# A change to a kernel

A Trainium2 kernel in raw Bass. Each change is traced through the code before it is run; then its result is given, and at the end why.

## The inputs

From the reference program:

~~~python
kernel_name = 'mk_conv_seq_d4_conv_nchw192_r4_7481a6'
~~~

The reference program's inputs, by name, type and shape:

~~~text
x: float32 [16, 48, 16, 16]
L0_conv_en_g: float32 [48]
L0_conv_en_b: float32 [48]
L0_conv_n1_g: float32 [6, 48]
L0_conv_n1_b: float32 [6, 48]
L0_conv_qkv_w: float32 [6, 144, 48]
L0_conv_qkv_b: float32 [6, 144]
L0_conv_proj_w: float32 [6, 48, 48]
L0_conv_proj_b: float32 [6, 48]
L0_conv_rpb: float32 [6, 225, 6]
L0_conv_n2_g: float32 [6, 48]
L0_conv_n2_b: float32 [6, 48]
L0_conv_fc1_w: float32 [6, 192, 48]
L0_conv_fc1_b: float32 [6, 192]
L0_conv_fc2_w: float32 [6, 48, 192]
L0_conv_fc2_b: float32 [6, 48]
L0_conv_fn_g: float32 [48]
L0_conv_fn_b: float32 [48]
L0_conv_conv_w: float32 [48, 48, 3, 3]
L1_conv_norm1_g: float32 [48]
L1_conv_norm1_b: float32 [48]
L1_conv_w_sed: float32 [16, 48, 48]
L1_conv_proj_w: float32 [48, 48]
L1_conv_proj_b: float32 [48]
L1_conv_norm2_g: float32 [48]
L1_conv_norm2_b: float32 [48]
L1_conv_fc1_w: float32 [48, 192]
L1_conv_fc1_b: float32 [192]
L1_conv_fc2_w: float32 [192, 48]
L1_conv_fc2_b: float32 [48]
L2_conv_w1: float32 [12, 48]
L2_conv_gamma: float32 [12]
L2_conv_beta: float32 [12]
L2_conv_running_mean: float32 [12]
L2_conv_running_var: float32 [12]
L2_conv_w2: float32 [432, 12]
L2_conv_b2: float32 [432]
L2_conv_bias: float32 [48]
L3_conv_W_in: float32 [96, 48]
L3_conv_W_dw: float32 [96, 1, 3, 3]
L3_conv_b_dw: float32 [96]
L3_conv_W_xd: float32 [16, 96]
L3_conv_W_w: float32 [1152, 16]
L3_conv_W_l: float32 [384, 16]
L3_conv_W_u: float32 [384, 16]
L3_conv_W_d: float32 [384, 16]
L3_conv_w_m: float32 [4]
L3_conv_grn_gamma: float32 [96]
L3_conv_grn_beta: float32 [96]
L3_conv_ln_w: float32 [96]
L3_conv_ln_b: float32 [96]
L3_conv_W_out: float32 [48, 96]
~~~

## The kernel

This version passes the check below. Parts that the changes do not touch are left out, as marked.

~~~python
import numpy as np
from contextlib import ExitStack
import concourse.bass as bass
from concourse import mybir
from concourse.alu_op_type import AluOpType as ALU
F32 = mybir.dt.float32
BF16 = mybir.dt.bfloat16
ACT = mybir.ActivationFunctionType
AX = mybir.AxisListType
B, C, IMG = 16, 48, 16
HEADS, HD, BLOCKS, MLP = 6, 8, 6, 192
# ... lines 12 to 17 stand in the diff
HP = HEADS // 2
VW = 2 * HD
VO = SC // HD + HEADS
PADW = IMG + 2
EPS, GATE_EPS = 1e-5, 1e-7
# ... lines 23 to 25 left out
WIN = 113
KA = C + 1
# ... lines 28 to 31 left out
V_PROJ, V_FC1, V_FC2, V_GB, V_F1B, V_PB, V_B2 = (int(n) for n in np.cumsum([0, 96, 2 * 192, 96, 4, 2, 48]))
L1_COLS = V_B2 + 48
DIN, HB = 96, 8 * 256
ROW = 18 * 16
Q_XD, Q_OUT, Q_ONE, Q_BDW, Q_LN, Q_GRN, Q_WM, Q_MASK = (int(n) for n in np.cumsum([0, 128, 48, 96, 1, 2, 2, 4]))
# ... lines 37 to 45 left out
def build(nc, x_tok, wpack, rpb_raw, mask_in, ident_in, ident2_in, en_in, fn_in,
          conv_in, sed_in, sign_in, l1_in, l2_in,
          front_in, taps_in, gates_in, l3_in, spread_in, out):
    with ExitStack() as ctx:
# ... lines 50 to 56 left out
        def l0(name, shape, dt=F32):
            return l0_memory.enter_context(nc.sbuf_tensor(name, shape, dt))
        def sem(name):
            return ctx.enter_context(nc.semaphore(name))
# ... lines 61 to 66 left out
        ident = sb("ident", [128, 128])
# ... lines 68 to 75 left out
        neg_half8 = sb("neg_half8", [128, 16])
# ... lines 77 to 80 left out
        ypad = l01("ypad", [64 + C, B, PADW, PADW])
        conv_w = l01("conv_w", [64 + C, 6, 64])
        signs = l01("signs", [96, 128])
# ... lines 84 to 90 stand in the diff
        wmean = l0("wmean", [128, 9])
# ... lines 92 to 99 stand in the diff
        for s in range(2):
            t = Step()
            t.za, t.zb = l0(f"za{s}", [128, TILES, 64]), l0(f"zb{s}", [128, TILES, 64])
            t.sqa, t.sqb = l0(f"sqa{s}", [128, TILES, C + 1]), l0(f"sqb{s}", [128, TILES, C + 1])
            t.sta, t.stb = l0(f"sta{s}", [128, 2, TILES]), l0(f"stb{s}", [128, 2, TILES])
            t.xa, t.xb = l0(f"xa{s}", [128, 256]), l0(f"xb{s}", [128, 256])
            t.q = l0(f"q{s}", [120, 256])
            t.k = l0(f"k{s}", [120, 3, 256])
            t.mx = l0(f"mx{s}", [128, 2, 2, HEADS])
            t.d = l0(f"d{s}", [128, 4, HEADS, N])
            t.pt = l0(f"pt{s}", [128, 4, HP, 128])
            t.v = l0(f"v{s}", [128, 4, 2, HP * VO])
# ... lines 112 to 117 left out
        y2 = l1("y2", [128, 16, 256])
        x1 = l1("wx", [128, 32, C])
        xc1, sq1, z1 = l1("wxc", [128, 32, C]), l1("wsq", [128, 32, C]), l1("wz", [128, 32, C])
        st1 = l1("st1", [128, 4, 4, 8])
# ... lines 122 to 155 left out
        ld_ident, ld_const, ld_en, ld_mask = sem("ld_ident"), sem("ld_const"), sem("ld_en"), sem("ld_mask")
        ld_x, ld_w, ld_rpb = sems("ld_x", CHUNKS), sems("ld_w", BLOCKS), sems("ld_rpb", BLOCKS)
# ... lines 158 to 164 stand in the diff
        pe_wT, pe_qk, pe_v, pe_S, pe_PT = sem("pe_wT"), sem("pe_qk"), sem("pe_v"), sems("pe_S", 2), sems("pe_PT", 2)
        pe_O, pe_oT, pe_proj, pe_zT, pe_f1a, pe_f1b, pe_f2, pe_fin = (sem(n) for n in (
            "pe_O", "pe_oT", "pe_proj", "pe_zT", "pe_f1a", "pe_f1b", "pe_f2", "pe_fin"))
        xa_ready, xb_in, q_ready, k_ready, v_ready = (sem(n) for n in (
            "xa_ready", "xb_in", "q_ready", "k_ready", "v_ready"))
        mx_ready, d_ready, p_ready, pt_ready = sems("mx_ready", 2), sems("d_ready", 2), sems("p_ready", 2), sems("pt_ready", 2)
        rd_ready, on_ready, o_ready, x1_ready, x2_ready = (sem(n) for n in (
            "rd_ready", "on_ready", "o_ready", "x1_ready", "x2_ready"))
        g1_made, g2_made = sem("g1_made"), sem("g2_made")
        y_act, y_dve = sem("y_act"), sem("y_dve")
        stored = sem("stored")
        ld_sed, sed_ready, ld_late, conv_ready, late_set = (sem(n) for n in (
            "ld_sed", "sed_ready", "ld_late", "conv_ready", "late_set"))
        conv_done, back_done = sem("conv_done"), sem("back_done")
        act_maps, dve_maps = sem("act_maps"), sem("dve_maps")
        var_ready, rstd_ready, norm_ready, zT_done, xs_ready, bias_added = (sem(n) for n in (
            "var_ready", "rstd_ready", "norm_ready", "zT_done", "xs_ready", "bias_added"))
        dve_step, sed_done, h_ready, proj1_done, fc1_done, g1_ready, fc2_done, x1_final = (sem(n) for n in (
            "dve_step", "sed_done", "h_ready", "proj1_done", "fc1_done", "g1_ready", "fc2_done", "x1_final"))
        x2T_done, pooled_ready, t_done, t_ready, wt_done, bn_ready, a_ready = (sem(n) for n in (
# ... lines 185 to 198 left out
        def live(n):
            return 0 <= n < SLOTS
# ... lines 201 to 209 left out
        def sum_columns(t, r):
            v = t.v[64 * r:64 * r + 64, :, :, SC // HD + r:]
            return bass.AP(v.tensor, v.offset, [v.ap[0], [HP * VO, 8], [VO + 2, HP], [1, 1]])
        def chunk(t, n):
            return t[:, 8 * n:8 * n + 8, :]
        B8 = [t[:, i, :] for t in (*sc_bank, hid_bank, y_bank, z_bank) for i in range(t.shape[1])]
# ... lines 216 to 221 left out
        def _(sp):
# ... lines 223 to 241 left out
            for dst, src in ((conv_w[:], conv_in), (l1w[:], l1_in), (l2w[:], l2_in), (front_w[:], front_in),
                             (taps_w[:], taps_in), (l3w[:], l3_in), (spread[:], spread_in)):
                sp.dma_start(dst, src).then_inc(ld_late, 16)
# ... lines 245 to 247 left out
            sp.wait_ge(y_act, CHUNKS)
            sp.wait_ge(y_dve, CHUNKS)
# ... lines 250 to 257 left out
        def _(pool):
            pool.memset(neg_half[:], -0.5).then_inc(set_ln, 1)
            for sq in (sqe, sqf, st[0].sqa, st[1].sqa, st[0].sqb, st[1].sqb):
                pool.memset(sq[:, :, C:C + 1], EPS).then_inc(set_ln, 1)
            for t in st:
                for z in (t.za, t.zb):
                    pool.memset(z[:, :, C:C + 1], 1.0).then_inc(set_ln, 1)
# ... lines 265 to 312 stand in the diff
            sw = sed_w[0:96, :].rearrange("p (k e) -> p k e", e=C)
            pool.tensor_tensor(sw, sw, signs[:].unsqueeze(2).to_broadcast([96, 128, C]), ALU.mult).then_inc(sed_ready, 1)
            pool.wait_ge(y_act, CHUNKS)
            pool.wait_ge(y_dve, CHUNKS)
            pool.wait_ge(ld_late, 16 * 7)
            pool.memset(neg_half8[:], -0.5).then_inc(late_set, 1)
# ... lines 319 to 321 left out
            pool.memset(a2[:], 0.0).then_inc(late_set, 1)
            pool.wait_ge(late_set, 5)
# ... lines 324 to 332 stand in the diff
            pool.wait_ge(bn_ready, 1)
            pool.tensor_tensor(bn_var, bn_var, neg_half8[0:64, 0:1],
                               ALU.pow).then_inc(bn_ready, 1)
            pool.wait_ge(x1_final, 4)
            for half in a3:
                pool.memset(half[:], 0.0).then_inc(late_set, 1)
            pool.wait_ge(late_set, 7)
            for e in range(4):
                pool.wait_ge(a_ready, 8 * e + 8)
                for shift in range(2):
                    src = a2[64:64 + C, 2 * e:2 * e + 2, shift:PADW, :]
                    dst = a3[1][64 * shift:64 * shift + C, 2 * e:2 * e + 2, 0:PADW - shift, :]
                    if e or shift:
                        pool.wait_ge(maps_copied[1], 2 * e + shift)
                    pool.tensor_copy(dst, src).then_inc(maps_copied[1], 1)
# ... lines 348 to 384 left out
                    accumulate(y[:], gsum[u % 2][:], y_added)
            tail_rstd(1)
# ... lines 387 to 422 stand in the diff
                dve.tensor_reduce(wmean[:], w, AX.X, ALU.add).then_inc(centred, 1)
                dve.wait_ge(centred, 2 * b + 1)
                dve.scalar_tensor_tensor(w, wmean[:].unsqueeze(2).to_broadcast([128, 9, C]), -1.0 / C, w,
                                         ALU.mult, ALU.add).then_inc(centred, 1)
            def squares_a(n):
                if not live(n):
# ... lines 429 to 435 stand in the diff
            def variance_a(n):
                if live(n):
                    t = st[n % 2]
                    dve.wait_ge(sq1_done, n + 1)
                    dve.tensor_reduce(t.sta[:, 0], t.sqa[:], AX.X, ALU.add).then_inc(var1, 1)
            def normal_a(n):
                if not live(n):
                    return
                t, x = st[n % 2], x_all[:, n % CHUNKS]
                dve.wait_ge(rstd1, n + 1)
# ... lines 446 to 451 left out
                for half in range(2):
                    rows = slice(64 * half, 64 * half + 64)
# ... lines 454 to 466 left out
            def take_v(n):
# ... lines 468 to 473 left out
                for b in range(2):
                    src = y_ps[64 * b:64 * b + 64, 0:4 * C].rearrange("p (q h c) -> p q h c", q=4, h=HP)
# ... lines 476 to 516 left out
            def add_proj(n):
# ... lines 518 to 525 left out
                for half in range(2):
                    rows = slice(64 * half, 64 * half + 64)
# ... lines 528 to 540 left out
            def normal_b(n):
                if live(n):
                    t, x = st[n % 2], x_all[:, n % CHUNKS]
                    dve.wait_ge(rstd2, n + 1)
# ... lines 545 to 548 left out
            def add_mlp(n):
                if live(n):
                    x = x_all[:, n % CHUNKS]
                    dve.wait_ge(pe_f2, n + 1)
                    dve.tensor_tensor(x, z_ps[:, 0:4 * C].rearrange("p (t c) -> p t c", c=C), x, ALU.add).then_inc(x2_ready, 1)
            def final_stats(c):
                x = x_all[:, c]
                dve.wait_ge(x2_ready, SLOTS - CHUNKS + c + 1)
                dve.scalar_tensor_tensor(sqf[:, :, 0:C], x, 1.0 / C, x, ALU.mult, ALU.mult).then_inc(sqf_done, 1)
                dve.wait_ge(sqf_done, c + 1)
                if c:
                    dve.wait_ge(rstdf, c)
                dve.tensor_reduce(stf[:, 0], sqf[:], AX.X, ALU.add).then_inc(varf, 1)
            def final_normal(c):
                dve.wait_ge(rstdf, c + 1)
                if c >= 4:
# ... lines 565 to 577 stand in the diff
                dve.wait_ge(hi_done, b + 1)
                dve.tensor_tensor(rpb_sb[:, cols], rpb_sb[:, cols], bias_hm[0:64, cols], ALU.subtract).then_inc(rest_done, 1)
            def table_low(b):
                w = SC * (1 + b % 2)
                dve.wait_ge(mid_done, b + 1)
                for u in range(1 + b % 2):
                    low = bias_lm[0:64, L_OFF[b] + w * u:L_OFF[b] + w * (u + 1)]
# ... lines 585 to 606 stand in the diff
                maxima(k - 2, 1)
# ... lines 608 to 624 stand in the diff
                if k % CHUNKS == 2 and k // CHUNKS < BLOCKS - 1:
# ... lines 626 to 638 stand in the diff
            def step(op):
# ... lines 640 to 668 stand in the diff
                dve.wait_ge(done, n + 1)
                dve.wait_ge(bias_added, 4 * k + n + 1)
# ... lines 671 to 677 stand in the diff
                cols = graw[:, g * 4 * DIN:(g + 1) * 4 * DIN].rearrange("p (d c) -> p d c", d=4)
                step(dve.tensor_tensor(cols, cols, l3w[:, Q_WM:Q_WM + 4].unsqueeze(2).to_broadcast([128, 4, DIN]), ALU.mult))
            for k in range(3):
                step(dve.tensor_copy(gpart[k][:], graw[:]))
                if k < 2:
                    step(dve.tensor_tensor(graw[:], graw[:], gpart[k][:], ALU.subtract))
            step(dve.tensor_scalar(gates_w[:], gpart[0][:], l3w[:, Q_MASK:Q_MASK + 1], None, ALU.mult))
# ... lines 685 to 691 stand in the diff
                dve.wait_ge(x2T_done, k + 1)
                dve.tensor_copy(x2_rows(k), B8[(4 + k) % 8][0:C, :].rearrange("p (i y x) -> p y x i", i=4, x=4)).then_inc(dve_maps, 1)
            dve.wait_ge(act_maps, 6)
            dve.wait_ge(dve_maps, 6)
            dve.tensor_reduce(pooled[:], x2[:, :, :, 1:1 + IMG], AX.XY, ALU.add).then_inc(pooled_ready, 1)
            dve.wait_ge(bn_ready, 2)
            bn = [l2w[0:64, U_BN + k:U_BN + k + 1] for k in range(4)]
            step(dve.tensor_tensor(bn[0], bn[0], bn[3], ALU.mult))
            dve.wait_ge(t_done, 1)
            step(dve.tensor_scalar(t2[:, 0], B8[4][0:64, 0:8], 1.0 / 256, bn[2], ALU.mult, ALU.subtract))
            step(dve.tensor_scalar(t2[:, 1], t2[:, 0], bn[0], bn[1], ALU.mult, ALU.add))
# ... lines 703 to 706 left out
            for j0 in range(0, 8, 2):
                for n, tap in enumerate((3, 0, 1, 2)):
                    for j in (j0, j0 + 1):
                        if tap == 3:
                            dve.tensor_scalar(a2[:, j, 1:17, 1:17], x2[:, j, :, 0:16], wt2[:, 3, j:j + 1],
                                              l2w[0:112, U_BIAS:U_BIAS + 1], ALU.mult, ALU.add).then_inc(a_ready, 1)
# ... lines 713 to 730 left out
            def rows(ap, s, half):
# ... lines 732 to 845 left out
        def _(act):
            def affine_a(n):
# ... lines 848 to 856 left out
                act.activation(t.xa[0:WIN], y_ps[0:WIN, 0:256], ACT.Identity, scale=w[0:WIN, W_GB:W_GB + 1],
                               bias=w[0:WIN, W_GB + 1:W_GB + 2]).then_inc(xa_ready, 1)
            def affine_b(n):
                if live(n):
# ... lines 861 to 865 left out
                    act.activation(t.xb[0:WIN], y_ps[0:WIN, 0:256], ACT.Identity, scale=w[0:WIN, W_GB + 2:W_GB + 3],
                                   bias=w[0:WIN, W_GB + 3:W_GB + 4]).then_inc(xb_in, 1)
            def take_q(n):
                if live(n):
# ... lines 870 to 872 left out
                    act.activation(st[n % 2].q[:], hid_bank[0:120, 0, 0:256], ACT.Copy, scale=HD ** -0.5).then_inc(q_ready, 1)
# ... lines 874 to 878 left out
            def take_PT(n, u):
                if live(n):
# ... lines 881 to 883 left out
                    act.activation(st[n % 2].pt[:, u::2].rearrange("p v h n -> p v (h n)"), sc_bank[u][:, :, 0:SC],
                                   ACT.Copy).then_inc(pt_ready[u], 1)
            def gelu(n):
                if live(n):
                    t = st[n % 2]
# ... lines 889 to 892 left out
                    act.wait_ge(pe_f1b, n + 1)
# ... lines 894 to 904 stand in the diff
                act.wait_ge(ld_rpb[b], 16)
                act.activation(bias_hm[0:64, cols], rpb_sb[:, cols], ACT.Copy).then_inc(hi_done, 1)
            def table_middle(b):
# ... lines 908 to 910 left out
                act.activation(bias_hm[64:128, T_OFF[b]:T_OFF[b] + w], rest, ACT.Copy)
                for u in range(1 + b % 2):
                    op = act.activation(bias_lm[0:64, L_OFF[b] + w * u:L_OFF[b] + w * (u + 1)], rest, ACT.Copy)
# ... lines 914 to 917 left out
            for k in range(SLOTS + 3):
                take_PT(k - 2, 0)
# ... lines 920 to 925 stand in the diff
                affine_a(k)
                if k % CHUNKS == 1 and k // CHUNKS < BLOCKS - 1:
# ... lines 928 to 952 stand in the diff
                               B8[iy][0:96, :].rearrange("p (j y x) -> p j y x", j=2, x=4), ACT.Gelu).then_inc(h_ready, 1)
            for n in range(4):
                act.wait_ge(zT_done, 4 + n + 1)
                affine(xs[:, 2 * n:2 * n + 2, :].rearrange("p a k -> p (a k)"), B8[n][0:96, :], V_GB + 2)
            for t in range(4):
                for u in range(4):
                    act.wait_ge(fc1_done, 4 * t + u + 1)
                    act.activation(g1[:, u, 512 * t:512 * (t + 1)], B8[4 + u][0:96, :], ACT.Gelu,
                                   bias=l1w[0:96, V_F1B + u % 2:V_F1B + u % 2 + 1]).then_inc(g1_ready, 1)
            act.wait_ge(late_set, 5)
            for k in (0, 2, 4, 6):
                act.wait_ge(x2T_done, k + 1)
                act.activation(x2_rows(k), B8[(4 + k) % 8][0:C, :].rearrange("p (i y x) -> p y x i", i=4, x=4), ACT.Copy).then_inc(act_maps, 1)
# ... lines 966 to 984 left out
            def take_x3(e):
                act.wait_ge(x3_done, e + 1)
                for b in range(2):
                    src = B8[(3, 6)[e % 2] if e < 4 else 6 + e % 2][0:DIN, 256 * b:256 * (b + 1)]
# ... lines 989 to 991 left out
                    for dst, order in ((straight, "p (y n s) -> p y n s"), (crossed, "p (n s y) -> p n s y")):
                        act.activation(dst, src.rearrange(order, n=2, s=8), ACT.Identity,
                                       bias=l3w[0:DIN, Q_BDW:Q_BDW + 1]).then_inc(x3_ready, 1)
# ... lines 995 to 1055 left out
        def _(pe):
# ... lines 1057 to 1199 left out
            def fc1_a(n):
# ... lines 1201 to 1208 left out
                for u in range(2):
                    rows = slice(64 * u, 64 * u + KA)
# ... lines 1211 to 1225 left out
                                       skip_group_check=True)
                op.then_inc(pe_f2, 1)
# ... lines 1228 to 1244 stand in the diff
                scores(k - 1, 1)
                windows_T(k)
# ... lines 1247 to 1250 left out
                bias(k, 0)
# ... lines 1252 to 1254 left out
                values(k - 1, 0)
                values(k - 1, 1)
# ... lines 1257 to 1303 stand in the diff
            for c in range(8):
# ... lines 1305 to 1310 left out
            for e in range(8):
                for j in range(2):
                    col = 192 * (e % 2) + 96 * j
                    op = pe.matmul(B8[4 + e // 2][:, col:col + 96], hs[:, j, 128 * e:128 * e + 128],
# ... lines 1315 to 1321 stand in the diff
                    for r in range(2):
# ... lines 1323 to 1541 left out
    l0 = {k[8:]: v for k, v in inp.items() if k.startswith("L0_conv_")}
# ... lines 1543 to 1554 left out
        rows = slice(C * r, C * r + C)
# ... lines 1556 to 1601 left out
    l0 = {k[8:]: v for k, v in inp.items() if k.startswith("L0_conv_")}
    bias, mask = bias_layout(l0["rpb"])
# ... lines 1604 to 1641 left out
~~~

## The check

Each version is built for the chip and then run in the instruction-level simulator with its race detector on. The run must end, and the outputs must be finite and agree with the reference within bounds. A version can fail by a data race, a semaphore race, a deadlock, NaN or inf, wrong values, a read of memory that it has not written, or a refusal by the build. The simulator fills memory that was never written with NaN and refuses most reads of bytes that still belong to an earlier tile.

## Change 1, to the kernel above

~~~diff
--- before.py
+++ after.py
@@ -12,6 +12,9 @@
 N = 64
 CHUNK_B = 2
 CHUNKS = B // CHUNK_B
+EMBED = ((0, 1), (1, 4), (4, 8))
+FIN_BANK, CONV_BANK, BACK_BANK = (0, 1, 2, 3, 2, 3, 2, 3), (0, 1, 4, 5), (2, 3, 6, 7)
+NORM_BANK = (0, 4, 1, 5)
 SLOTS = BLOCKS * CHUNKS
 TILES = 4
 SC = HEADS * N
@@ -84,7 +87,7 @@
         l1w = l01("l1w", [128, L1_COLS])
         en_gb = l0("en_gb", [128, 2, C])
         fn_gb = l0("fn_gb", [120, 5])
-        neg_half = l0("neg_half", [128, TILES])
+        neg_half = l0("neg_half", [128, 16])
         ones = l0("ones", [1, 128])
         perms = l0("perms", [128, 2, 128])
         wts = l0("wts", [128, BLOCKS, W_COLS])
@@ -92,8 +95,8 @@
         bias_hm = l0("bias_hm", [128, T_COLS], BF16)
         bias_lm = l0("bias_lm", [128, L_COLS], BF16)
         x_all = l0("x_all", [128, CHUNKS, TILES, C])
-        xe, sqe = l0("xe", [128, TILES, C]), l0("sqe", [128, TILES, C + 1])
-        ste = l0("ste", [128, 4, TILES])
+        sqe = l0("sqe", [128, 16, C + 1])
+        ste = l0("ste", [128, 4, CHUNKS * TILES])
         sqf, stf = l0("sqf", [128, TILES, C + 1]), l0("stf", [128, 2, TILES])
         zf = l0("zf", [128, 4, TILES, 64])
         st = []
@@ -158,7 +161,7 @@
         set_ln, set_v, set_on, set_ypad = sem("set_ln"), sem("set_v"), sem("set_on"), sem("set_ypad")
         hi_done, rest_done, mid_done, tables_done = sem("hi_done"), sem("rest_done"), sem("mid_done"), sem("tables_done")
         centred = sem("centred")
-        emb, emb_rstd, emb_done = sem("emb"), sem("emb_rstd"), sem("emb_done")
+        emb, emb_rstd, emb_mean, emb_done = sem("emb"), sem("emb_rstd"), sem("emb_mean"), sem("emb_done")
         sq1_done, var1, rstd1, z1_ready = sem("sq1_done"), sem("var1"), sem("rstd1"), sem("z1_ready")
         sq2_done, var2, rstd2, z2_ready = sem("sq2_done"), sem("var2"), sem("rstd2"), sem("z2_ready")
         sqf_done, varf, rstdf, zf_ready = sem("sqf_done"), sem("varf"), sem("rstdf"), sem("zf_ready")
@@ -265,48 +268,52 @@
                     pool.memset(z[:, :, C + 1:64], 0.0).then_inc(set_ln, 1)
             pool.memset(ones[:], 1.0).then_inc(set_ln, 1)
             pool.wait_ge(set_ln, 16)
-            pool.wait_ge(emb, 4)
-            pool.tensor_tensor(ste[:, 2], ste[:, 1], neg_half[:], ALU.pow).then_inc(emb_rstd, 1)
+            def rstd_e(g):
+                lo, hi = EMBED[g]
+                pool.wait_ge(emb, 4 * g + 4)
+                pool.tensor_tensor(ste[:, 2, TILES * lo:TILES * hi], ste[:, 1, TILES * lo:TILES * hi], neg_half[:, 0:TILES * (hi - lo)],
+                                   ALU.pow).then_inc(emb_rstd, 1)
+            def set_values():
+                for t in st:
+                    pool.memset(t.v[:], 0.0).then_inc(set_v, 1)
+                pool.wait_ge(set_v, 5)
+                for s, t in enumerate(st):
+                    for r in range(2):
+                        pool.memset(sum_columns(t, r), 1.0).then_inc(set_v, 1)
+                    pool.wait_ge(set_v, 7 + 2 * s)
+                for t in st:
+                    pool.memset(t.on[:, :, C:C + 1], 1.0).then_inc(set_on, 1)
+                    pool.memset(t.on[:, :, C + 1:64], 0.0).then_inc(set_on, 1)
+                pool.memset(zf[:, :, :, C:C + 1], 1.0).then_inc(set_on, 1)
+                pool.memset(zf[:, :, :, C + 1:64], 0.0).then_inc(set_on, 1)
+                pool.wait_ge(set_v, 9)
+                pool.wait_ge(set_on, 6)
+            def rstd_a(n):
+                if live(n):
+                    pool.wait_ge(var1, n + 1)
+                    pool.tensor_tensor(st[n % 2].sta[:, 1], st[n % 2].sta[:, 0], neg_half[:, 0:TILES], ALU.pow).then_inc(rstd1, 1)
+            def rstd_b(n):
+                if live(n):
+                    pool.wait_ge(var2, n + 1)
+                    pool.tensor_tensor(st[n % 2].stb[:, 1], st[n % 2].stb[:, 0], neg_half[:, 0:TILES], ALU.pow).then_inc(rstd2, 1)
+            def rstd_f(c):
+                pool.wait_ge(varf, c + 1)
+                pool.tensor_tensor(stf[:, 1], stf[:, 0], neg_half[:, 0:TILES], ALU.pow).then_inc(rstdf, 1)
+            rstd_e(0)
             pool.wait_ge(emb_rstd, 1)
             for b in (0, 2, 4):
                 pool.memset(bias_lm[64:128, L_OFF[b]:L_OFF[b] + SC], 0.0).then_inc(set_v, 1)
             pool.wait_ge(set_v, 3)
-            for t in st:
-                pool.memset(t.v[:], 0.0).then_inc(set_v, 1)
-            pool.wait_ge(set_v, 5)
-            for s, t in enumerate(st):
-                for r in range(2):
-                    pool.memset(sum_columns(t, r), 1.0).then_inc(set_v, 1)
-                pool.wait_ge(set_v, 7 + 2 * s)
-            for t in st:
-                pool.memset(t.on[:, :, C:C + 1], 1.0).then_inc(set_on, 1)
-                pool.memset(t.on[:, :, C + 1:64], 0.0).then_inc(set_on, 1)
-            pool.memset(zf[:, :, :, C:C + 1], 1.0).then_inc(set_on, 1)
-            pool.memset(zf[:, :, :, C + 1:64], 0.0).then_inc(set_on, 1)
-            pool.wait_ge(set_v, 9)
-            pool.wait_ge(set_on, 6)
-            def rstd_e(c):
-                if c < CHUNKS:
-                    pool.wait_ge(emb, 5 * c + 4)
-                    pool.tensor_tensor(ste[:, 2], ste[:, 1], neg_half[:], ALU.pow).then_inc(emb_rstd, 1)
-            def rstd_a(n):
-                if live(n):
-                    pool.wait_ge(var1, n + 1)
-                    pool.tensor_tensor(st[n % 2].sta[:, 1], st[n % 2].sta[:, 0], neg_half[:], ALU.pow).then_inc(rstd1, 1)
-            def rstd_b(n):
-                if live(n):
-                    pool.wait_ge(var2, n + 1)
-                    pool.tensor_tensor(st[n % 2].stb[:, 1], st[n % 2].stb[:, 0], neg_half[:], ALU.pow).then_inc(rstd2, 1)
-            def rstd_f(c):
-                pool.wait_ge(varf, c + 1)
-                pool.tensor_tensor(stf[:, 1], stf[:, 0], neg_half[:], ALU.pow).then_inc(rstdf, 1)
             for k in range(SLOTS + 4):
-                rstd_e(k + 1)
                 if k >= 45:
                     rstd_f(k - 45)
                 rstd_b(k - 3)
                 rstd_a(k)
                 if k == 0:
+                    rstd_e(1)
+                    set_values()
+                    rstd_e(2)
+                if k == 1:
                     pool.memset(ypad[:], 0.0).then_inc(set_ypad, 1)
             rstd_f(7)
             pool.wait_ge(ld_sed, 32)
@@ -324,9 +331,10 @@
             def bcast8(ap):
                 return ap.unsqueeze(1).to_broadcast([128, 8, C])
             for k, col in enumerate((V_PB, V_B2)):
+                for p, n in enumerate((0, 1, 2, 3) if k else (0, 2, 1, 3)):
+                    pool.wait_ge(var_ready, 4 * k + p + 1)
+                    pool.tensor_tensor(st1[:, n, 3], st1[:, n, 2], neg_half8[:, 0:8], ALU.pow).then_inc(rstd_ready, 1)
                 for n in range(4):
-                    pool.wait_ge(var_ready, 4 * k + n + 1)
-                    pool.tensor_tensor(st1[:, n, 3], st1[:, n, 2], neg_half8[:, 0:8], ALU.pow).then_inc(rstd_ready, 1)
                     pool.tensor_tensor(chunk(x1, n), chunk(x1, n), bcast8(l1w[:, col:col + C]), ALU.add).then_inc(bias_added, 1)
             bn_var = l2w[0:64, U_BN + 3:U_BN + 4]
             pool.tensor_scalar(bn_var, bn_var, EPS, None, ALU.add).then_inc(bn_ready, 1)
@@ -387,36 +395,38 @@
             tail_norms(1)
         @block.vector
         def _(dve):
-            def embed_stats(c):
-                if c >= CHUNKS:
-                    return
-                x, e = x_all[:, c], 5 * c
-                dve.wait_ge(ld_x[c], 16)
-                dve.tensor_reduce(ste[:, 0], x, AX.X, ALU.add).then_inc(emb, 1)
-                dve.wait_ge(emb, e + 1)
-                dve.scalar_tensor_tensor(xe[:], ste[:, 0].unsqueeze(2).to_broadcast([128, TILES, C]), -1.0 / C, x,
-                                         ALU.mult, ALU.add).then_inc(emb, 1)
-                dve.wait_ge(emb, e + 2)
-                dve.scalar_tensor_tensor(sqe[:, :, 0:C], xe[:], 1.0 / C, xe[:], ALU.mult, ALU.mult).then_inc(emb, 1)
-                dve.wait_ge(emb, e + 3)
-                dve.tensor_reduce(ste[:, 1], sqe[:], AX.X, ALU.add).then_inc(emb, 1)
-            def embed(c):
-                if c >= CHUNKS:
-                    return
-                x, e = x_all[:, c], 5 * c
-                if c == 0:
+            def embedding(g):
+                lo, hi = EMBED[g]
+                return x_all[:, lo:hi].rearrange("p c t k -> p (c t) k"), slice(TILES * lo, TILES * hi), TILES * (hi - lo)
+            def wide(ap, n):
+                return ap.unsqueeze(2).to_broadcast([128, n, C])
+            def embed_centre(g):
+                x, ts, n = embedding(g)
+                for c in range(*EMBED[g]):
+                    dve.wait_ge(ld_x[c], 16)
+                dve.tensor_reduce(ste[:, 0, ts], x, AX.X, ALU.add).then_inc(emb, 1)
+                dve.wait_ge(emb, 4 * g + 1)
+                dve.scalar_tensor_tensor(x, wide(ste[:, 0, ts], n), -1.0 / C, x, ALU.mult, ALU.add).then_inc(emb, 1)
+            def embed_square(g):
+                x, ts, n = embedding(g)
+                dve.wait_ge(emb, 4 * g + 2)
+                dve.scalar_tensor_tensor(sqe[:, 0:n, 0:C], x, 1.0 / C, x, ALU.mult, ALU.mult).then_inc(emb, 1)
+                dve.wait_ge(emb, 4 * g + 3)
+                dve.tensor_reduce(ste[:, 1, ts], sqe[:, 0:n], AX.X, ALU.add).then_inc(emb, 1)
+            def embed_finish(g):
+                x, ts, n = embedding(g)
+                if g == 0:
                     dve.wait_ge(ld_en, 16)
-                dve.wait_ge(emb_rstd, c + 1)
-                dve.tensor_tensor(xe[:], xe[:], ste[:, 2].unsqueeze(2).to_broadcast([128, TILES, C]), ALU.mult).then_inc(emb_done, 1)
-                dve.wait_ge(emb_done, 4 * c + 1)
-                dve.tensor_tensor(xe[:], xe[:], en_gb[:, 0].unsqueeze(1).to_broadcast([128, TILES, C]), ALU.mult).then_inc(emb_done, 1)
-                dve.wait_ge(emb_done, 4 * c + 2)
-                dve.tensor_tensor(xe[:], xe[:], en_gb[:, 1].unsqueeze(1).to_broadcast([128, TILES, C]), ALU.add).then_inc(emb_done, 1)
-                dve.wait_ge(emb_done, 4 * c + 3)
-                dve.tensor_reduce(ste[:, 3], xe[:], AX.X, ALU.add).then_inc(emb, 1)
-                dve.wait_ge(emb, e + 5)
-                dve.scalar_tensor_tensor(x, ste[:, 3].unsqueeze(2).to_broadcast([128, TILES, C]), -1.0 / C, xe[:],
-                                         ALU.mult, ALU.add).then_inc(emb_done, 1)
+                dve.wait_ge(emb_rstd, g + 1)
+                dve.tensor_tensor(x, x, wide(ste[:, 2, ts], n), ALU.mult).then_inc(emb_done, 1)
+                dve.wait_ge(emb_done, 4 * g + 1)
+                dve.tensor_tensor(x, x, en_gb[:, 0].unsqueeze(1).to_broadcast([128, n, C]), ALU.mult).then_inc(emb_done, 1)
+                dve.wait_ge(emb_done, 4 * g + 2)
+                dve.tensor_tensor(x, x, en_gb[:, 1].unsqueeze(1).to_broadcast([128, n, C]), ALU.add).then_inc(emb_done, 1)
+                dve.wait_ge(emb_done, 4 * g + 3)
+                dve.tensor_reduce(ste[:, 3, ts], x, AX.X, ALU.add).then_inc(emb_mean, 1)
+                dve.wait_ge(emb_mean, g + 1)
+                dve.scalar_tensor_tensor(x, wide(ste[:, 3, ts], n), -1.0 / C, x, ALU.mult, ALU.add).then_inc(emb_done, 1)
             def centre(b):
                 dve.wait_ge(ld_w[b], 16)
                 w = wts[:, b, W_PROJ:W_GB].rearrange("p (g c) -> p g c", c=C)
@@ -429,7 +439,7 @@
                     return
                 t, x = st[n % 2], x_all[:, n % CHUNKS]
                 if n < CHUNKS:
-                    dve.wait_ge(emb_done, 4 * n + 4)
+                    dve.wait_ge(emb_done, 4 * (0 if n < 1 else 1 if n < 4 else 2) + 4)
                 else:
                     dve.wait_ge(x2_ready, n - CHUNKS + 1)
                 dve.scalar_tensor_tensor(t.sqa[:, :, 0:C], x, 1.0 / C, x, ALU.mult, ALU.mult).then_inc(sq1_done, 1)
@@ -565,13 +575,12 @@
                     dve.wait_ge(pe_fin, c - 3)
                 dve.tensor_tensor(zf[:, c % 4, :, 0:C], x_all[:, c], stf[:, 1].unsqueeze(2).to_broadcast([128, TILES, C]),
                                   ALU.mult).then_inc(zf_ready, 1)
-            def fill_shifted(c):
-                dve.wait_ge(y_act, c + 1)
-                for u in range(2):
-                    rows = slice(64 * u, 64 * u + C)
-                    src = B8[c % 4][rows, 0:256].rearrange("p (b y x) -> p b y x", b=2, x=IMG)
-                    dst = ypad[64:64 + C, 2 * c:2 * c + 2, 8 * u:8 * u + 8, 1:1 + IMG]
-                    op = dve.tensor_scalar(dst, src, fn_gb[rows, 0:1], fn_gb[rows, 1:2], ALU.mult, ALU.add)
+            def fill(c):
+                dve.wait_ge(pe_fin, c + 1)
+                src = B8[FIN_BANK[c]][64:64 + C, 0:256].rearrange("p (b y x) -> p b y x", b=2, x=IMG)
+                for s in range(2):
+                    dst = ypad[64 * s:64 * s + C, 2 * c:2 * c + 2, 9 - s:17 - s, 1:1 + IMG]
+                    op = dve.tensor_scalar(dst, src, fn_gb[64:64 + C, 0:1], fn_gb[64:64 + C, 1:2], ALU.mult, ALU.add)
                 op.then_inc(y_dve, 1)
             def table_rest(b):
                 cols = slice(T_OFF[b], T_OFF[b] + SC * (1 + b % 2))
@@ -585,22 +594,30 @@
                     op = dve.tensor_tensor(low, rpb_sb[:, T_OFF[b]:T_OFF[b] + w], low, ALU.subtract)
                 op.then_inc(tables_done, 1)
             dve.wait_ge(set_ln, 16)
-            embed_stats(0)
+            embed_centre(0)
+            embed_square(0)
             table_rest(0)
-            embed(0)
+            embed_finish(0)
             table_low(0)
-            dve.wait_ge(set_v, 9)
-            dve.wait_ge(set_on, 6)
             dve.wait_ge(ld_const, 16 * 3)
             for k in range(SLOTS + 4):
-                embed_stats(k + 1)
                 if k >= 45:
                     final_stats(k - 45)
+                if k == 51:
+                    fill(4)
+                    final_normal(6)
+                    fill(5)
                 invert(k - 3)
                 divide(k - 3)
                 subtract(k - 2, 0, 1)
                 take_o(k - 3)
+                if k == 1:
+                    embed_centre(1)
                 normal_a(k - 1)
+                if k == 1:
+                    embed_square(1)
+                    embed_centre(2)
+                    embed_square(2)
                 add_proj(k - 3)
                 squares_b(k - 3)
                 variance_b(k - 3)
@@ -608,17 +625,31 @@
                 subtract(k - 2, 1, 0)
                 subtract(k - 2, 1, 1)
                 normal_b(k - 3)
+                if k == 50:
+                    fill(2)
+                    fill(3)
+                if k == 2:
+                    dve.wait_ge(set_v, 9)
+                    dve.wait_ge(set_on, 6)
                 take_v(k - 2)
                 take_k(k - 1)
+                if k == 1:
+                    embed_finish(1)
                 squares_a(k)
                 variance_a(k)
                 add_mlp(k - 4)
                 maxima(k - 1, 0)
                 subtract(k - 1, 0, 0)
-                embed(k + 1)
-                if k >= 45:
+                if 45 <= k < 51:
                     final_normal(k - 45)
-                if k == 0:
+                if k == 40:
+                    dve.wait_ge(ld_late, 16 * 7)
+                    dve.tensor_tensor(conv_w[64:64 + C, 1, 0:C], conv_w[64:64 + C, 1, 0:C], ident[64:64 + C, 64:64 + C], ALU.add).then_inc(conv_ready, 1)
+                if k == 49:
+                    fill(0)
+                    fill(1)
+                if k == 2:
+                    embed_finish(2)
                     centre(0)
                 if k % CHUNKS == 4 and k // CHUNKS < BLOCKS - 1:
                     centre(k // CHUNKS + 1)
@@ -626,13 +657,10 @@
                     table_rest(k // CHUNKS + 1)
                 if k % CHUNKS == 5 and k // CHUNKS < BLOCKS - 1:
                     table_low(k // CHUNKS + 1)
-                if k >= 50:
-                    fill_shifted(2 * (k - 50))
-                    fill_shifted(2 * (k - 50) + 1)
             final_stats(7)
             final_normal(7)
-            for c in range(4, CHUNKS):
-                fill_shifted(c)
+            fill(6)
+            fill(7)
             dve.wait_ge(y_act, CHUNKS)
             dve.wait_ge(y_dve, CHUNKS)
             chain = [0]
@@ -640,29 +668,25 @@
                 chain[0] += 1
                 op.then_inc(dve_step, 1)
                 dve.wait_ge(dve_step, chain[0])
-            dve.wait_ge(ld_late, 16 * 7)
-            dve.tensor_tensor(conv_w[64:64 + C, 1, 0:C], conv_w[64:64 + C, 1, 0:C], ident[64:64 + C, 64:64 + C], ALU.add).then_inc(conv_ready, 1)
-            for e in (1, 3):
-                dve.wait_ge(conv_done, e + 1)
-                dve.tensor_copy(y2[:, 2 * e:2 * e + 2, :].rearrange("p b k -> p (b k)"), B8[e][:]).then_inc(dve_maps, 1)
             def b8(ap):
                 return ap.unsqueeze(2).to_broadcast([128, 8, C])
-            def half_norms(k, source):
-                for n in range(4):
-                    source(n)
-                    x, xc, sq = chunk(x1, n), chunk(xc1, n), chunk(sq1, n)
-                    step(dve.tensor_reduce(st1[:, n, 0], x, AX.X, ALU.add))
-                    step(dve.scalar_tensor_tensor(xc, b8(st1[:, n, 0]), -1.0 / C, x, ALU.mult, ALU.add))
-                    step(dve.tensor_tensor(sq, xc, xc, ALU.mult))
-                    step(dve.tensor_reduce(st1[:, n, 1], sq, AX.X, ALU.add))
-                    dve.tensor_scalar(st1[:, n, 2], st1[:, n, 1], 1.0 / C, EPS, ALU.mult, ALU.add).then_inc(var_ready, 1)
-                for n in range(4):
-                    dve.wait_ge(rstd_ready, 4 * k + n + 1)
-                    dve.tensor_tensor(chunk(z1, n), chunk(xc1, n), b8(st1[:, n, 3]), ALU.mult).then_inc(norm_ready, 1)
+            def half_stats(k, n):
+                x, xc, sq = chunk(x1, n), chunk(xc1, n), chunk(sq1, n)
+                step(dve.tensor_reduce(st1[:, n, 0], x, AX.X, ALU.add))
+                step(dve.scalar_tensor_tensor(xc, b8(st1[:, n, 0]), -1.0 / C, x, ALU.mult, ALU.add))
+                step(dve.tensor_tensor(sq, xc, xc, ALU.mult))
+                step(dve.tensor_reduce(st1[:, n, 1], sq, AX.X, ALU.add))
+                dve.tensor_scalar(st1[:, n, 2], st1[:, n, 1], 1.0 / C, EPS, ALU.mult, ALU.add).then_inc(var_ready, 1)
+            def half_normal(k, p, n):
+                dve.wait_ge(rstd_ready, 4 * k + p + 1)
+                dve.tensor_tensor(chunk(z1, n), chunk(xc1, n), b8(st1[:, n, 3]), ALU.mult).then_inc(norm_ready, 1)
+            def take_map(e):
+                dve.wait_ge(conv_done, e + 1)
+                dve.tensor_copy(y2[:, 2 * e:2 * e + 2, :].rearrange("p b k -> p (b k)"), B8[CONV_BANK[e]][:]).then_inc(dve_maps, 1)
             def take_conv(n):
                 for e in (2 * (n % 2), 2 * (n % 2) + 1):
                     dve.wait_ge(back_done, e + 1)
-                    both = B8[4 + e][:, 0:4 * 112].rearrange("p (i c) -> p i c", c=112)
+                    both = B8[BACK_BANK[e]][:, 0:4 * 112].rearrange("p (i c) -> p i c", c=112)
                     pair = 4 * (n // 2) + e
                     step(dve.tensor_copy(x1[:, 4 * pair:4 * pair + 4, :], both[:, :, 64 * (n // 2):64 * (n // 2) + C]))
             def add_back(n, bk, done, k, final=None):
@@ -671,7 +695,13 @@
                 op = dve.tensor_tensor(chunk(x1, n), B8[bk + n][:, 0:8 * C].rearrange("p (i c) -> p i c", c=C),
                                        chunk(x1, n), ALU.add)
                 op.then_inc(final, 1) if final else step(op)
-            half_norms(0, take_conv)
+            for g in range(2):
+                take_map(2 * g + 1)
+                for n in (g, 2 + g):
+                    take_conv(n)
+                    half_stats(0, n)
+                for p, n in ((2 * g, g), (2 * g + 1, 2 + g)):
+                    half_normal(0, p, n)
             step(dve.tensor_tensor(taps_w[:], taps_w[:], front_w[:].unsqueeze(1).to_broadcast([64 + C, 6, DIN]), ALU.mult))
             dve.wait_ge(ld_gates, 16)
             for g in (4, 5):
@@ -685,7 +715,11 @@
             for k in (1, 2):
                 step(dve.scalar_tensor_tensor(gates_w[:], gpart[k][:], l3w[:, Q_MASK + k:Q_MASK + k + 1], gates_w[:],
                                               ALU.mult, ALU.add))
-            half_norms(1, lambda n: add_back(n, 4, proj1_done, 0))
+            for n in range(4):
+                add_back(n, 4, proj1_done, 0)
+                half_stats(1, n)
+            for n in range(4):
+                half_normal(1, n, n)
             for n in range(4):
                 add_back(n, 0, fc2_done, 1, x1_final)
             for k in (1, 3, 5, 7):
@@ -894,11 +928,10 @@
                     act.activation(t.g2[:], z_ps[:, 0:256], ACT.Gelu).then_inc(g2_made, 1)
             def fill(c):
                 act.wait_ge(pe_fin, c + 1)
-                for u in range(2):
-                    rows = slice(64 * u, 64 * u + C)
-                    src = B8[c % 4][rows, 0:256].rearrange("p (b y x) -> p b y x", b=2, x=IMG)
-                    dst = ypad[0:C, 2 * c:2 * c + 2, 1 + 8 * u:9 + 8 * u, 1:1 + IMG]
-                    op = act.activation(dst, src, ACT.Identity, scale=fn_gb[rows, 0:1], bias=fn_gb[rows, 1:2])
+                src = B8[FIN_BANK[c]][0:C, 0:256].rearrange("p (b y x) -> p b y x", b=2, x=IMG)
+                for s in range(2):
+                    dst = ypad[64 * s:64 * s + C, 2 * c:2 * c + 2, 1 - s:9 - s, 1:1 + IMG]
+                    op = act.activation(dst, src, ACT.Identity, scale=fn_gb[0:C, 0:1], bias=fn_gb[0:C, 1:2])
                 op.then_inc(y_act, 1)
             def table_high(b):
                 cols = slice(T_OFF[b], T_OFF[b] + SC * (1 + b % 2))
@@ -920,6 +953,8 @@
                 exponential(k - 2, 1)
                 take_q(k - 1)
                 affine_b(k - 3)
+                if k == 50:
+                    fill(3)
                 take_PT(k - 2, 1)
                 gelu(k - 3)
                 exponential(k - 1, 0)
@@ -928,25 +963,28 @@
                     table_high(k // CHUNKS + 1)
                 if k % CHUNKS == 4 and k // CHUNKS < BLOCKS - 1:
                     table_middle(k // CHUNKS + 1)
-                if k >= 49:
-                    fill(2 * (k - 49))
-                    fill(2 * (k - 49) + 1)
-            for c in range(4, CHUNKS):
-                fill(c)
+                if k == 49:
+                    for c in range(3):
+                        fill(c)
+                if k == 50:
+                    fill(4)
+                    fill(5)
+            fill(6)
+            fill(7)
             act.wait_ge(y_act, CHUNKS)
             act.wait_ge(y_dve, CHUNKS)
             act.wait_ge(ld_late, 16 * 7)
             for e in (0, 2):
                 act.wait_ge(conv_done, e + 1)
-                act.activation(y2[:, 2 * e:2 * e + 2, :].rearrange("p b k -> p (b k)"), B8[e][:], ACT.Copy).then_inc(act_maps, 1)
+                act.activation(y2[:, 2 * e:2 * e + 2, :].rearrange("p b k -> p (b k)"), B8[CONV_BANK[e]][:], ACT.Copy).then_inc(act_maps, 1)
             def affine(dst, src, col):
                 act.activation(dst, src, ACT.Identity, scale=l1w[0:96, col:col + 1],
                                bias=l1w[0:96, col + 1:col + 2]).then_inc(xs_ready, 1)
-            for n in range(4):
-                act.wait_ge(zT_done, n + 1)
+            for p, n in enumerate((0, 2, 1, 3)):
+                act.wait_ge(zT_done, p + 1)
                 for j in range(2):
                     affine(xs[:, j::2, 64 * n:64 * n + 64].rearrange("p i (y x) -> p y i x", x=4),
-                           B8[4 + n][0:96, 256 * j:256 * j + 256].rearrange("p (y i x) -> p y i x", i=4, x=4), V_GB)
+                           B8[NORM_BANK[n]][0:96, 256 * j:256 * j + 256].rearrange("p (y i x) -> p y i x", i=4, x=4), V_GB)
             for iy in range(4):
                 act.wait_ge(sed_done, iy + 1)
                 act.activation(hs[:].rearrange("p j (y i x) -> p j y i x", i=4, x=4)[:, :, :, iy, :],
@@ -1228,17 +1266,37 @@
             def final_T(c):
                 pe.wait_ge(zf_ready, c + 1)
                 if c >= 4:
-                    pe.wait_ge(y_act, c - 3)
-                    pe.wait_ge(y_dve, c - 3)
+                    pe.wait_ge(y_act, c - 1)
+                    pe.wait_ge(y_dve, c - 1)
                 for b in range(2):
                     z = zf[:, c % 4, 2 * b:2 * b + 2, :].rearrange("p u c -> p (u c)")
-                    op = pe.matmul(B8[c % 4][:, 128 * b:128 * b + 128], z, perms[:, 1], start=True, stop=True)
+                    op = pe.matmul(B8[FIN_BANK[c]][:, 128 * b:128 * b + 128], z, perms[:, 1], start=True, stop=True)
                 op.then_inc(pe_fin, 1)
+            def conv(e):
+                pe.wait_ge(y_act, 5 + e)
+                pe.wait_ge(y_dve, 5 + e)
+                for kx in range(3):
+                    for ky in (0, 2):
+                        for half in range(2):
+                            op = pe.matmul(B8[CONV_BANK[e]][64 * half:64 * half + 64, :], conv_w[:, kx + 3 * (ky // 2), :],
+                                           ypad[:, 8 * half + 2 * e:8 * half + 2 * e + 2, ky:ky + IMG, kx:kx + IMG],
+                                           start=(kx == 0 and ky == 0), stop=(kx == 2 and ky == 2))
+                op.then_inc(conv_done, 1)
+            def back(e):
+                if e < 2:
+                    pe.wait_ge(y_act, 7 + e)
+                    pe.wait_ge(y_dve, 7 + e)
+                if e % 2:
+                    pe.wait_ge(dve_maps, e // 2 + 1)
+                else:
+                    pe.wait_ge(act_maps, e // 2 + 1)
+                pixels = y2[0:64 + C, 2 * e:2 * e + 2, :].rearrange("p b (k i) -> p i (b k)", i=4)
+                for i in range(4):
+                    op = pe.transpose(B8[BACK_BANK[e]][:, 112 * i:112 * i + 112], pixels[:, i], ident[0:112, 0:112])
+                op.then_inc(back_done, 1)
             pe.wait_ge(ld_ident, 16)
             pe.wait_ge(ld_const, 16 * 3)
             pe.wait_ge(set_ln, 16)
-            pe.wait_ge(set_v, 9)
-            pe.wait_ge(set_on, 6)
             for k in range(SLOTS + 3):
                 bias(k - 1, 1)
                 proj(k - 2)
@@ -1257,47 +1315,38 @@
                 fc1_a(k - 2)
                 fc1_b(k - 2)
                 if k == 48:
-                    for c in range(4):
-                        final_T(c)
+                    final_T(0)
+                    final_T(1)
                 values_T(k - 1)
-                if k >= 49:
-                    final_T(k - 45)
-            for c in (6, 7):
-                final_T(c)
+                if k == 48:
+                    final_T(2)
+                    final_T(3)
+                if k == 49:
+                    final_T(4)
+                    final_T(5)
+            final_T(6)
             pe.wait_ge(set_ypad, 1)
-            pe.wait_ge(y_act, CHUNKS)
-            pe.wait_ge(y_dve, CHUNKS)
             pe.wait_ge(conv_ready, 1)
-            def back(e):
-                if e % 2:
-                    pe.wait_ge(dve_maps, e // 2 + 1)
-                else:
-                    pe.wait_ge(act_maps, e // 2 + 1)
-                pixels = y2[0:64 + C, 2 * e:2 * e + 2, :].rearrange("p b (k i) -> p i (b k)", i=4)
-                for i in range(4):
-                    op = pe.transpose(B8[4 + e][:, 112 * i:112 * i + 112], pixels[:, i], ident[0:112, 0:112])
-                op.then_inc(back_done, 1)
-            for e in range(4):
-                for kx in range(3):
-                    for ky in (0, 2):
-                        for half in range(2):
-                            op = pe.matmul(B8[e][64 * half:64 * half + 64, :], conv_w[:, kx + 3 * (ky // 2), :],
-                                           ypad[:, 8 * half + 2 * e:8 * half + 2 * e + 2, ky:ky + IMG, kx:kx + IMG],
-                                           start=(kx == 0 and ky == 0), stop=(kx == 2 and ky == 2))
-                op.then_inc(conv_done, 1)
-                if e:
-                    back(e - 1)
+            conv(0)
+            conv(1)
+            final_T(7)
+            conv(2)
+            back(0)
+            back(1)
+            conv(3)
+            pe.wait_ge(x2_ready, SLOTS)
+            back(2)
             back(3)
-            def pairs_T(k, bk):
-                for n in range(4):
-                    pe.wait_ge(norm_ready, 4 * k + n + 1)
+            def pairs_T(k):
+                for p, n in enumerate((0, 1, 2, 3) if k else (0, 2, 1, 3)):
+                    pe.wait_ge(norm_ready, 4 * k + p + 1)
                     z = z1[:, 8 * n:8 * n + 8, :].rearrange("p (e j i) c -> p e j (i c)", e=2, j=2)
                     for e in range(2):
                         for j in range(2):
                             a = 2 * e + j if k else 2 * j + e
-                            op = pe.transpose(B8[bk + n][0:96, 128 * a:128 * (a + 1)], z[:, e, j], ident[:])
+                            op = pe.transpose(B8[n if k else NORM_BANK[n]][0:96, 128 * a:128 * (a + 1)], z[:, e, j], ident[:])
                     op.then_inc(zT_done, 1)
-            pairs_T(0, 4)
+            pairs_T(0)
             pe.wait_ge(xs_ready, 8)
             pe.wait_ge(sed_ready, 1)
             sw = sed_w[0:96, :].rearrange("p (a c m) -> p a c m", a=8, c=8)
@@ -1315,7 +1364,7 @@
                                    l1w[0:96, V_PROJ:V_PROJ + 96], start=True, stop=True)
                 if e % 2:
                     op.then_inc(proj1_done, 1)
-            pairs_T(1, 0)
+            pairs_T(1)
             def fc2_late(t):
                 pe.wait_ge(g1_ready, 4 * t + 4)
                 for a in range(4):
~~~

### Trace

1. Hunks, in order.
   - Constants EMBED, FIN_BANK, CONV_BANK, BACK_BANK, NORM_BANK.
   - `neg_half` becomes [128,16]; `xe` goes; `sqe` becomes [128,16,49]; `ste` becomes [128,4,32].
   - New semaphore `emb_mean`.
   - Pool: grouped `rstd_e`, with `set_values` moved into k=0 and the ypad memset into k=1.
   - Pool tail: `pow` order 0,2,1,3 and late bias adds.
   - DVE: grouped embedding, split `fill`, conv_w edit at k=40, reordered norms.
   - ACT: `fill` on half the rows, new places, NORM_BANK reads.
   - PE: no set_v/set_on wait, moved `final_T`, overlapped conv/back, new banks.

2. Sizes. Group 2 has 4 chunks x 4 tiles = 16, which fits `sqe` and `neg_half`. `ste` takes 8*4 = 32. Bytes per partition: sqe +2352, xe -768, ste +448, neg_half +48, so +2080. The total cannot be formed from the printed lines. `xe` has no remaining printed use. The EPS memset `sq[:, :, C:C + 1]` covers all 16 tiles, and set_ln still sums to 1+6+8+1 = 16.

3. Do the emb counts fit? Each group adds 2 in centre and 2 in square. Group 0 gives 1..4, group 1 gives 5..8, group 2 gives 9..12. Waits are 4g+1, 4g+2, 4g+3, and Pool waits 4g+4: 4, 8, 12. Reuse of `sqe` by group 2 waits for emb 10, which requires group 1's reduce (8). emb_done adds 4 per group; `squares_a` waits 4 (n=0), 8 (n=1..3), 12 (n=4..7). Finish(1) runs at k=1 before squares_a(1), and finish(2) at k=2 before squares_a(4). Counts agree.

4. Can the start deadlock? Pool k=0: rstd_a(0) needs var1=1, from DVE k=0. Then rstd_e(1) needs emb 8, reached in DVE k=1 after normal_a(0), whose rstd1=1 is already issued. set_values waits on nothing outside Pool. rstd_e(2) needs emb 12, also DVE k=1, reached without Pool's help. DVE finish(1) needs emb_rstd 2, issued before set_values. DVE k=2 waits set_v 9, set_on 6, which Pool k=0 gives: 3+2+4 = 9 and 4+2 = 6. No cycle.

5. PE lost its set_v and set_on waits. Who orders t.v, t.on, zf and the bias_lm zeros? take_v(0) is at DVE k=2, just after the new waits, so values follow through v_ready. `divide(0)` is at k=3. The bias_lm zeros come before `pool.wait_ge(set_v, 3)`, which precedes rstd_a(0), then normal_a(0), whose output windows_T(0) consumes. `bias(k, 0)` follows `windows_T(k)` in the PE loop, and `bias(k - 1, 1)` is dead at k=0. The wait inside windows_T is left out, but it reads normal_a's product. Ordered through rstd1.

6. centre(0) moves from k=0 to k=2. Its first consumer in block 0 is `proj(0)` at PE k=2, which depends on take_o(0) in DVE k=3. PE's wait on `centred` is left out; the printed order leaves no circular need.

7. Does the split `fill` cover the same pixels? ACT takes PSUM rows 0:48, image rows 0..7, to ypad[0:48] rows 1:9 and ypad[64:112] rows 0:8. DVE takes rows 64:112 to rows 9:17 and 8:16. The removed code wrote 1+8u and 8u: the same set. The two engines write disjoint pieces. Scalars `fn_gb[64:64 + C]` match the input partitions, and 112 < 120.

8. Now ACT and DVE may read one bank at once, since DVE no longer waits y_act. Is that a collision? ACT covers partitions 0-47, quadrants 0 and 1; DVE covers 64-111, quadrants 2 and 3. The Trainium skill (PSUM) states that different quadrants of one bank may be accessed at the same time. Allowed, unless the detector works by whole bank.

9. FIN_BANK reuse. final_T(4) into bank 2 needs fill(2): waits y >= 3. c=5, bank 3: y >= 4. c=6: y >= 5, fill(4). c=7: y >= 6, fill(5). Each is exact. zf[c%4] is guarded by pe_fin >= c-3.

10. Tail deadlock, by hand.
    - DVE k=49: final_normal(4) needs pe_fin 1; fill(0) and fill(1) need pe_fin 1, 2. PE issues final_T(0), (1) before values_T(47). What PE needs before that is slot 47's pt and slot 46's z2, both earlier in DVE k=49. Good.
    - ACT's fill(2) at k=49 waits pe_fin 3, behind values_T(47), which needs DVE k=50's divide(47). DVE gets there without ACT k=50. gelu(46) precedes ACT's fills.
    - DVE k=50: fill(2), (3) come after normal_b(47), pe_fin 3 and 4 by then.
    - PE k=49 end: final_T(4), y >= 3; final_T(5), zf_ready 6 from DVE k=50 and y >= 4, met by ACT fill(3) ahead of gelu(47).
    - DVE k=51: fill(4), final_normal(6), fill(5). PE final_T(6) needs zf_ready 7 and y >= 5. Then final_normal(7), fill(6), fill(7).
    - PE conv(0) y >= 5, conv(1) y >= 6, final_T(7), conv(2) y >= 7, and conv(3) y >= 8 after final_T(7). Closes.

11. conv inputs: conv(e) reads batches 2e.. and 8+2e.., chunks e and 4+e, and waits 5+e. Right. Banks: 0 and 1 were last read by fill(0), fill(1). Banks 4 and 5 (conv 2, 3) were last read by ACT's gelu(47), ahead of fill(6), so y_act >= 7 covers it.

12. back: bank 2 waits y >= 7 (fill 6), bank 3 waits y >= 8 (fill 7). Banks 6 and 7 wait x2_ready 48, after DVE's add_proj and add_mlp, plus the ACT order above. act_maps 1 needs conv_done 1; dve_maps 1 needs conv_done 2. back(3) needs take_map(3), behind half_normal(0,1,2), which needs rstd_ready 2, from Pool's first two trips. Pool adds bias only after four var_ready, but nothing in DVE's g loop waits bias_added. No cycle.

13. Norm order: var_ready 0,2,1,3 on DVE, Pool, PE and ACT alike; take_conv(2) reads back 0 and 1, x1 tiles 16..23, chunk 2. pairs_T(0) writes banks 0,1,4,5 after act_maps 2 and dve_maps 2, so the conv copies are out. sed follows xs_ready 8. `add_back` waits bias_added 4k+n+1, still in order 0..3, after x1's readers.

14. y2 is in l1; its neighbours suggest reuse of l0 bytes. ACT and DVE still wait both y counts of 8 first, which implies final_T(7) and add_mlp(47) finished. The k=40 edit of conv_w waits ld_late 112; the SP lines before those loads are left out, but they precede SP's y_act wait. ident was awaited by PE long before.

15. Weighing: no fault is found. The riskiest access is the concurrent ACT/DVE read of one FIN_BANK bank, closed by the disjoint quadrants of `[0:C]` and `[64:64 + C]`. Next is the bias_lm read without set_v, closed by `pool.wait_ge(set_v, 3)` before rstd_a(0). The remaining doubt lies in unseen lines. The forecast is a pass.

Verdict before the run: it passes the check (chance of passing: 80 in 100).

### Result

The version passed the check.

## Why change 1 passed

A near version deadlocked:

~~~text
DeadlockException: Deadlock detected!
simulate(): machine quiescent with 72 timeline(s) still parked — deadlock:
  core 0 I-158: parked on SemWait { wait: SyncWait { sync_type: semaphore, id: 133, ant_name: Some("emb"), wait_mode: sem_ge_imm, wait_value: Some(14), wait_reg: None }, receive_overhead_ns: 35 }
  core 0 I-4820: parked on SemWait { wait: SyncWait { sync_type: semaphore, id: 170, ant_name: Some("d_ready0"), wait_mode: sem_ge_imm, wait_value: Some(2), wait_reg: None }, receive_overhead_ns: 8 }
[cut]
~~~

From that version to this one:

~~~diff
--- before.py
+++ after.py
@@ -162,5 +162,5 @@
         hi_done, rest_done, mid_done, tables_done = sem("hi_done"), sem("rest_done"), sem("mid_done"), sem("tables_done")
         centred = sem("centred")
-        emb, emb_rstd, emb_done = sem("emb"), sem("emb_rstd"), sem("emb_done")
+        emb, emb_rstd, emb_mean, emb_done = sem("emb"), sem("emb_rstd"), sem("emb_mean"), sem("emb_done")
         sq1_done, var1, rstd1, z1_ready = sem("sq1_done"), sem("var1"), sem("rstd1"), sem("z1_ready")
         sq2_done, var2, rstd2, z2_ready = sem("sq2_done"), sem("var2"), sem("rstd2"), sem("z2_ready")
@@ -271,5 +271,5 @@
             def rstd_e(g):
                 lo, hi = EMBED[g]
-                pool.wait_ge(emb, 5 * g + 4)
+                pool.wait_ge(emb, 4 * g + 4)
                 pool.tensor_tensor(ste[:, 2, TILES * lo:TILES * hi], ste[:, 1, TILES * lo:TILES * hi], neg_half[:, 0:TILES * (hi - lo)],
                                    ALU.pow).then_inc(emb_rstd, 1)
@@ -406,11 +406,11 @@
                     dve.wait_ge(ld_x[c], 16)
                 dve.tensor_reduce(ste[:, 0, ts], x, AX.X, ALU.add).then_inc(emb, 1)
-                dve.wait_ge(emb, 5 * g + 1)
+                dve.wait_ge(emb, 4 * g + 1)
                 dve.scalar_tensor_tensor(x, wide(ste[:, 0, ts], n), -1.0 / C, x, ALU.mult, ALU.add).then_inc(emb, 1)
             def embed_square(g):
                 x, ts, n = embedding(g)
-                dve.wait_ge(emb, 5 * g + 2)
+                dve.wait_ge(emb, 4 * g + 2)
                 dve.scalar_tensor_tensor(sqe[:, 0:n, 0:C], x, 1.0 / C, x, ALU.mult, ALU.mult).then_inc(emb, 1)
-                dve.wait_ge(emb, 5 * g + 3)
+                dve.wait_ge(emb, 4 * g + 3)
                 dve.tensor_reduce(ste[:, 1, ts], sqe[:, 0:n], AX.X, ALU.add).then_inc(emb, 1)
             def embed_finish(g):
@@ -425,6 +425,6 @@
                 dve.tensor_tensor(x, x, en_gb[:, 1].unsqueeze(1).to_broadcast([128, n, C]), ALU.add).then_inc(emb_done, 1)
                 dve.wait_ge(emb_done, 4 * g + 3)
-                dve.tensor_reduce(ste[:, 3, ts], x, AX.X, ALU.add).then_inc(emb, 1)
-                dve.wait_ge(emb, 5 * g + 5)
+                dve.tensor_reduce(ste[:, 3, ts], x, AX.X, ALU.add).then_inc(emb_mean, 1)
+                dve.wait_ge(emb_mean, g + 1)
                 dve.scalar_tensor_tensor(x, wide(ste[:, 3, ts], n), -1.0 / C, x, ALU.mult, ALU.add).then_inc(emb_done, 1)
             def centre(b):
~~~

The easiest place to break was the `emb` count, because the new order issues two groups' statistics before the first of them is finished. At `k == 1` the vector engine runs `embed_centre(1)`, `embed_square(1)`, `embed_centre(2)` and `embed_square(2)`; `embed_finish(1)` comes later in that trip and `embed_finish(2)` only at `k == 2`.

The near version kept the mean's increment on `emb` and waited `5 * g + ...`. Group 0 gave 5, and group 1's centre and square brought 9. `embed_centre(2)`'s first reduce made 10, then its wait asked for 11. The missing increment was `embed_finish(1)`'s, further down the same in-order queue, so the vector engine stuck there. The message's `emb` wait of 14 is the GpSimd wait `5 * g + 4` at g = 2. The vector wait of 11 is likely among the cut lines, and the `d_ready0` wait is likely a consumer starved behind it.

The passing version puts that increment on `emb_mean` and counts four per group: 4, 8, 12. `dve.wait_ge(emb, 4 * g + 1)` at g = 2 asks for 9, which the reduce just before it supplies. `dve.wait_ge(emb_mean, g + 1)` counts only finishes, which run in group order.

The deciding rule comes from code and message: a wait may count only increments that can precede it.

On a chip. No chip run of this version is shown, and a pass in the simulator leaves that open.

The trace in hindsight. Steps 3 and 4 decided it: 1..4, 5..8, 9..12 against Pool waits of 4, 8, 12, with the issue order at k=1. They recount correctly, though the risk of the mean's increment sharing `emb` is not named.

Step 10 is false in "slot 47's pt and slot 46's z2, both earlier in DVE k=49": `t.pt` is written by the scalar engine in `take_PT(k - 2, ...)` at its k=49; the vector engine only feeds that chain.

Left-out lines carried step 5 (`windows_T`), step 6 (`centred`), step 11 (gelu as last reader of banks 4 and 5; the printed gelu line reads `z_ps`) and step 14 (SP's loads).

The pass shows, for the simulator, that step 8's reads of one bank raised no fault in this run, which does not by itself tell how the detector works, and that step 2's space fits.

To carry over. When a software-pipelined reorder lets a later group's early stage run before an earlier group's last stage, recount each shared semaphore in the new issue order, and check that no wait needs an increment issued later on the same in-order queue.
